# A change to a kernel

A Trainium2 kernel in Tile. Each change is traced through the code before it is run; then its result is given, and at the end why.

## The inputs

From the reference program:

~~~python
kernel_name = 'mk_gnn_ffn_d4_gnn_r16_bab3b4'
~~~

The reference program's inputs, by name, type and shape:

~~~text
x: float32 [625, 512]
src: int32 [20000]
dst: int32 [20000]
edge_attr_4: float32 [20000, 4]
edge_attr_8: float32 [20000, 8]
L0_gnn_W1: float32 [512, 512]
L0_gnn_b1: float32 [512]
L0_gnn_W2: float32 [512, 512]
L0_gnn_b2: float32 [512]
L0_ffn_Ws: float32 [512, 8]
L0_ffn_bs: float32 [8]
L0_ffn_W1: float32 [8, 512, 128]
L0_ffn_b1: float32 [8, 128]
L0_ffn_W2: float32 [8, 128, 512]
L0_ffn_b2: float32 [8, 512]
L1_gnn_W_up0: float32 [128, 128]
L1_gnn_W_up1: float32 [128, 128]
L1_gnn_W_mlp1: float32 [8, 64]
L1_gnn_W_mlp2: float32 [64, 64]
L1_gnn_W_mlp3: float32 [64, 64]
L1_gnn_W_mlp4: float32 [64, 512]
L1_gnn_W_out0: float32 [256, 128]
L1_gnn_W_out1: float32 [256, 128]
L1_ffn_W1: float32 [128, 512]
L1_ffn_b1: float32 [128]
L1_ffn_W2: float32 [128, 128]
L1_ffn_b2: float32 [128]
L1_ffn_W3: float32 [512, 128]
L1_ffn_b3: float32 [512]
L2_gnn_W: float32 [512, 1024]
L2_gnn_b: float32 [512]
L2_ffn_W_ih: float32 [4, 2048, 512]
L2_ffn_W_hh: float32 [4, 2048, 512]
L2_ffn_b_ih: float32 [4, 2048]
L2_ffn_b_hh: float32 [4, 2048]
L2_ffn_W_sel: float32 [4, 1536]
L2_ffn_b_sel: float32 [4]
L3_gnn_W_l: float32 [512, 512]
L3_gnn_b_l: float32 [512]
L3_gnn_W_r: float32 [512, 512]
L3_gnn_gamma: float32 [512]
L3_gnn_beta: float32 [512]
L3_ffn_w_q: float32 [512, 512]
L3_ffn_keys: float32 [8, 256, 2, 32]
L3_ffn_weight_down_embed: float32 [4096, 512]
L3_ffn_weight_up_embed: float32 [4096, 512]
~~~

## The kernel

This version passes the check below. Parts that the changes do not touch are left out, as marked.

~~~python
import math
from contextlib import ExitStack
import concourse.bass as bass
import concourse.tile as tile
from concourse import mybir
from concourse.bass import ds
from concourse.masks import make_identity
from concourse._compat import with_exitstack
F32 = mybir.dt.float32
BF16 = mybir.dt.bfloat16
F16 = mybir.dt.float16
I32 = mybir.dt.int32
# ... lines 13 to 15 left out
AX = mybir.AxisListType
PSUM = bass.MemoryType.PSUM
DRAM = bass.MemoryType.DRAM
PE = mybir.EngineType.PE
DVE = mybir.EngineType.DVE
N = 625
D = 512
P = 125
NT = N // P
# ... lines 25 to 32 left out
IGFO = [0, 2, 1, 3]
@with_exitstack
def kernel_body(ctx: ExitStack, tc: tile.TileContext, a: dict, out: bass.AP):
# ... lines 36 to 52 left out
    src_i = keep.tile([P, EJ], I32, name="src_i")
# ... lines 54 to 88 left out
    with tc.tile_pool(name="w0", bufs=1) as w0:
# ... lines 90 to 109 left out
        with tc.tile_pool(name="ab1", bufs=1) as ab1, tc.tile_pool(name="ab", bufs=4) as ab:
            dst_i = ab1.tile([P, EJ], I32, name="dst_i")
# ... lines 112 to 118 left out
            for o, w in HALVES:
                with tc.tile_pool(name="abps", bufs=1, space=PSUM) as abps:
                    acc = [abps.tile([P, w], F32, name=f"adj{i}") for i in range(NT)]
                    for j in range(EJ):
# ... lines 123 to 127 left out
                        for i in range(NT):
                            nc.tensor.matmul(acc[i], hs[:, tok(i)], hd,
                                             start=(j == 0), stop=(j == EJ - 1))
                    for i in range(NT):
                        nc.any.tensor_copy(adj[:, i, o:o + w], acc[i])
        with tc.tile_pool(name="l0", bufs=1) as l0, tc.tile_pool(name="l0w", bufs=2) as l0w, \
                tc.tile_pool(name="l0ps", bufs=2, space=PSUM) as psum:
            pc = psum.tile([P, NT], F32, name="cnt")
# ... lines 136 to 149 left out
            for i, (w, b) in enumerate(gw):
                aggregated(psum, nT, n)
                for t in range(NT):
                    ps = psum.tile([P, D], F32, name="mm")
# ... lines 154 to 162 left out
            for t in range(NT):
                nc.vector.tensor_tensor(adj[:, t, tok(t)], adj[:, t, tok(t)], ident[:P, :P],
                                        ALU.subtract)
                ps = psum.tile([P, P], F32, name="mm")
                nc.tensor.matmul(ps, icnt[:, t:t + 1].to_broadcast([P, P]), ident[:P, :P],
# ... lines 168 to 177 left out
            for t in range(NT):
                ps = psum.tile([P, 8], F32, name="cnt")
# ... lines 180 to 182 left out
                mx = l0w.tile([P, 1], F32, name="mx")
                nc.vector.tensor_reduce(mx, lg, AX.X, ALU.max, negate=True)
                ex = l0w.tile([P, 8], F32, name="ex")
                nc.scalar.activation(ex, lg, AF.Exp, bias=mx)
                sm = l0w.tile([P, 1], F32, name="sm")
                nc.vector.tensor_reduce(sm, ex, AX.X, ALU.add)
# ... lines 189 to 198 left out
            for e in range(8):
# ... lines 200 to 204 left out
                for t in range(NT):
                    ps = psum.tile([P, D], F32, name="mm")
                    product(ps, [(hT[:, tok(t)], fw2[:, e, :]),
                                 (ident[:8, e:e + 1].to_broadcast([8, P]), fb2)])
# ... lines 209 to 212 left out
    with tc.tile_pool(name="l1", bufs=1) as l1:
# ... lines 214 to 238 left out
        ends = l1.tile([1, 3, NT], I32, name="ends")
        with tc.tile_pool(name="l1u", bufs=1) as l1u, tc.tile_pool(name="l1uw", bufs=2) as l1uw, \
                tc.tile_pool(name="l1ups", bufs=2, space=PSUM) as psum:
# ... lines 242 to 244 left out
            for t in range(NT):
# ... lines 246 to 251 left out
                ps = psum.tile([P, 4, 128], F32, name="mm")
# ... lines 253 to 258 left out
            dg_i = l1u.tile([NG, EG * P], I32, name="dg_i")
            nc.sync.dma_start(dg_i, a["dst"].rearrange("(g e) -> g e", g=NG))
# ... lines 261 to 263 left out
            nc.vector.tensor_reduce(lh[:, 0:1], dg, AX.X, ALU.min)
            nc.vector.tensor_reduce(lh[:, 1:2], dg, AX.X, ALU.max)
# ... lines 266 to 275 left out
            fl = l1u.tile([1, 3, NT], F32, name="fl")
# ... lines 277 to 283 left out
            nc.vector.tensor_reduce(fl[:, 0, :], at_g, AX.X, ALU.min)
            nc.vector.tensor_scalar(fl[:, 0, :], fl[:, 0, :], float(NG), float(NG - 1), ALU.add,
# ... lines 286 to 289 left out
            nc.vector.tensor_reduce(fl[:, 1, :], at_g, AX.X, ALU.max)
            nc.vector.scalar_tensor_tensor(fl[:, 1, :], fl[:, 0, :], 1.0, fl[:, 1, :], ALU.add,
                                           ALU.max)
            nc.vector.tensor_scalar(fl[:, 2, :], fl[:, 0, :], float(2 * P), None, ALU.mult)
            nc.vector.tensor_scalar(fl[:, 0:2, :], fl[:, 0:2, :], float(EG), None, ALU.mult)
            nc.vector.tensor_copy(ends, fl)
        with tc.tile_pool(name="eg", bufs=2) as eg, \
                tc.tile_pool(name="emlp", bufs=4, space=PSUM) as emlp:
# ... lines 298 to 308 left out
        with tc.tile_pool(name="ed", bufs=1) as ed, \
                tc.tile_pool(name="eacc", bufs=1, space=PSUM) as eacc:
            acc = [[eacc.tile([P, 512], F32, name=f"acc{b}{k}") for k in range(2)]
# ... lines 312 to 314 left out
            hot = [ed.tile([P, P], F32, name=f"hot{b}") for b in range(2)]
# ... lines 316 to 320 left out
            who = ed.tile([P, EG], I32, name="who")
# ... lines 322 to 324 left out
            with tc.tile_critical(), ExitStack() as sems:
                te, ac, ve, gp = nc.tensor, nc.scalar, nc.vector, nc.gpsimd
                h3w = h3T.rearrange("p g e -> p (g e)")
                def semaphore(name):
                    return sems.enter_context(nc.semaphore(f"l1_{name}"))
                def take(engine, sem, n):
                    engine.wait_ge(sem, n).then_inc(sem, -n)
                p2d_t, p2d_s, p2a, p2e, e2p, a2p, a2p_h, d2a, d2p, d2d, d2g, g2g, g2d_arm = (semaphore(n) for n in (
                    "p2d_t", "p2d_s", "p2a", "p2e", "e2p", "a2p", "a2p_h", "d2a", "d2p", "d2d", "d2g", "g2g", "g2d_arm"))
                g2d = [semaphore(f"g2d{v}") for v in range(EG)]
                def loop(engine, kind, i):
                    cur, end = regs[kind]
                    engine.reg_load(cur, ends[0:1, 0, i:i + 1])
                    engine.reg_load(end, ends[0:1, 1, i:i + 1])
# ... lines 339 to 344 left out
                for i in range(NT):
                    name, only, cur, end = loop(gp, "g", i)
                    nc.br(name, engines=only)
                    with nc.body(name, valid_engines=only):
                        j = gp.snap(cur, min_val=0, max_val=EJ - EG)
                        for v in range(EG):
                            gp.tensor_copy(who[:, v:v + 1], src_i[:, ds(j + v, 1)]).wait_op(
                                d2g, v + 1, "sem-ge").then_inc(g2g, 1)
                            take(gp, g2g, 1)
# ... lines 354 to 359 left out
                        take(gp, d2g, EG)
                        gp.reg_add(cur, cur, EG)
                        gp.br_lt(cur, end, on_true=name, on_false=f"{name}_done")
                    nc.switch_bb(f"{name}_done")
                for i in range(NT):
                    name, only, cur, end = loop(ve, "d", i)
                    nc.br(name, engines=only)
                    with nc.body(name, valid_engines=only):
                        j = ve.snap(cur, min_val=0, max_val=EJ - EG)
                        for v in range(EG):
# ... lines 370 to 372 left out
                            ve.tensor_scalar(hot[b], nodes[:, tok(i)], dst_f[:, ds(j + v, 1)], None,
                                             ALU.is_equal).wait_op(p2d_s, v + 1, "sem-ge")
                            take(ve, g2d_arm, 1)
# ... lines 376 to 378 left out
                            ve.scalar_tensor_tensor(d2, se[v][:, 2, :], y[2], d1, ALU.mult,
                                                    ALU.add).wait_op(
                                d2d, 3 * v + 1, "sem-ge").then_inc(d2d, 1)
                            ve.tensor_tensor(
                                aw[b], tp[b][:, 0:256].rearrange("p (k v) -> p k v", k=2),
                                se[v][:, 0:1, :].to_broadcast([P, 2, 128]), ALU.mult).wait_op(
                                p2d_t, v + 1, "sem-ge").then_inc(d2a, 1)
                            ve.scalar_tensor_tensor(d3, se[v][:, 3, :], y[3], d2, ALU.mult,
                                                    ALU.add).wait_op(
                                d2d, 3 * v + 2, "sem-ge").then_inc(d2d, 1)
                            ve.scalar_tensor_tensor(
                                msg[b][1][:, 1:4, :],
                                tp[b][:, 256:384].unsqueeze(1).to_broadcast([P, 3, 128]), y[0],
                                se[v][:, 1:4, :], ALU.mult, ALU.mult).then_inc(d2g, 1)
                            ve.tensor_tensor(msg[b][1][:, 0, :], tp[b][:, 384:512], d3,
                                             ALU.mult).wait_op(
                                d2d, 3 * v + 3, "sem-ge").then_inc(d2p, 1)
                        take(ve, p2d_s, EG)
                        take(ve, p2d_t, EG)
                        take(ve, d2d, 3 * EG)
                        ve.reg_add(cur, cur, EG)
                        ve.br_lt(cur, end, on_true=name, on_false=f"{name}_done")
# ... lines 401 to 403 left out
                for i in range(NT):
                    name, only, cur, end = loop(ac, "a", i)
                    ac.reg_load(cg, ends[0:1, 2, i:i + 1])
                    nc.br(name, engines=only)
                    with nc.body(name, valid_engines=only):
                        j = ac.snap(cur, min_val=0, max_val=EJ - EG)
                        for v in range(EG):
# ... lines 411 to 416 left out
                            for m in range(4):
                                last = ac.activation(msg[b][0][:, m, :], aw[b][:, min(m, 1), :],
                                                     AF.Copy, scale=ea4[:, m, ds(j + v, 1)])
                                if m == 0:
                                    last.wait_op(d2a, v + 1, "sem-ge")
                            last.then_inc(a2p, 1)
                        take(ac, p2a, EG)
                        take(ac, d2a, EG)
                        ac.reg_add(cg, cg, 2 * P)
                        ac.reg_add(cur, cur, EG)
                        ac.br_lt(cur, end, on_true=name, on_false=f"{name}_done")
                    nc.switch_bb(f"{name}_done")
                    flat = [ms[k][:, i].rearrange("p m v -> p (m v)") for k in range(2)]
                    take(ac, p2e, 1)
                    ac.copy(flat[0], acc[i % 2][0])
                    ac.activation(flat[1][:, 0:128], acc[i % 2][1][:, 0:128], AF.Copy,
                                  scale=1.0 / math.sqrt(3.0))
                    ac.copy(flat[1][:, 128:512], acc[i % 2][1][:, 128:512]).then_inc(e2p, 1)
                def radial(v):
                    r = slice(64 * (v // 2), 64 * (v // 2) + 64)
                    mm = te.matmul(tp[v % 2], h3g[r, (v % 2) * P:(v % 2 + 1) * P], wm4[r, :],
                                   start=True, stop=True)
                    if v == 0:
                        mm.wait_op(a2p_h, 1, "sem-ge")
                    mm.then_inc(p2d_t, 1)
                def sums(i, v, n):
                    for k in range(2):
                        mm = te.matmul(acc[i % 2][k], hot[v % 2],
                                       msg[v % 2][k].rearrange("p m v -> p (m v)"), start=False,
                                       stop=False)
                        mm.wait_op(d2p if k else a2p, n, "sem-ge").then_inc(p2d_s if k else p2a, 1)
                te.sem_inc(p2d_s, 2)
                te.sem_inc(p2a, 2)
                for i in range(NT):
                    name, only, cur, end = loop(te, "p", i)
                    take(te, e2p, 1)
                    for k in range(2):
                        te.matmul(acc[i % 2][k], zb[:, 0:P], zb, start=True, stop=False)
# ... lines 455 to 458 left out
                    take(te, a2p, EG - 1)
                    take(te, a2p_h, 1)
                    take(te, d2p, EG - 1)
                    te.reg_add(cur, cur, EG)
                    te.br_lt(cur, end, on_true=name, on_false=f"{name}_last")
                    with nc.body(name, valid_engines=only):
# ... lines 465 to 469 left out
                        take(te, a2p, EG)
                        take(te, a2p_h, 1)
                        take(te, d2p, EG)
                        te.reg_add(cur, cur, EG)
                        te.br_lt(cur, end, on_true=name, on_false=f"{name}_last")
                    nc.switch_bb(f"{name}_last")
                    sums(i, EG - 1, 1)
                    take(te, a2p, 1)
                    take(te, d2p, 1)
                    for k in range(2):
                        mm = te.matmul(acc[i % 2][k], zb[:, 0:P], zb, start=False, stop=True)
                    mm.then_inc(p2e, 1)
        with tc.tile_pool(name="l1ow", bufs=2) as l1ow, \
                tc.tile_pool(name="l1ops", bufs=2, space=PSUM) as psum:
            scale = 1.0 / (math.sqrt(256.0) * 10.0)
            for t in range(NT):
# ... lines 486 to 493 left out
                ps = psum.tile([P, 4, 128], F32, name="mm")
# ... lines 495 to 501 left out
    with tc.tile_pool(name="w2", bufs=1) as w2:
        whh = w2.tile([128, 4 * 8192], F32, name="whh")
        steps = N - 1
        dt = 1.0 / steps
        with tc.tile_pool(name="rk", bufs=1) as rk, tc.tile_pool(name="rkw", bufs=3) as rkw:
# ... lines 507 to 515 left out
            for i in range(2):
                nc.sync.dma_start(b12[:, i:i + 1], a[f"L1_ffn_b{i + 1}"].unsqueeze(1))
# ... lines 518 to 520 left out
            nc.sync.dma_start(b3r, a["L1_ffn_b3"].unsqueeze(0))
# ... lines 522 to 528 left out
            with tc.tile_pool(name="rkps0", bufs=1, space=PSUM) as psum:
# ... lines 530 to 547 left out
            for t in vs:
                nc.vector.tensor_copy(t, v.to_broadcast([128, N]))
# ... lines 550 to 552 left out
            cnt = rk.tile([128, 1], F32, name="moved")
            flag = rk.tile([1, 1], I32, name="flag")
            with tc.tile_pool(name="rkps", bufs=1, space=PSUM) as psum:
                p2, p1 = ([psum.tile([128, 512], F32, name=f"{n}{i}") for i in range(3)]
                          for n in ("p2", "p1"))
                pf = psum.tile([1, 1], F32, name="pf")
                with tc.tile_critical(), ExitStack() as sems:
                    te, ac, ve = nc.tensor, nc.scalar, nc.vector
                    three = [PE, mybir.EngineType.Activation, DVE]
                    class Channel:
                        def __init__(self, name, reader):
                            self.sem = sems.enter_context(nc.semaphore(name))
                            self.reader, self.n = reader, 0
                        def mark(self, ins):
                            ins.then_inc(self.sem, 1)
                            self.n += 1
                            return self, self.n
                    def after(ins, token):
                        return ins.wait_op(token[0].sem, token[1], "sem-ge") if token else ins
                    def wait(engine, token):
                        return engine.wait_ge(token[0].sem, token[1])
                    channels = [Channel(f"rk_{n}", r) for n, r in (
                        ("a2p", te), ("p2a", ac), ("p2d", ve), ("d2a", ac), ("a2d", ve),
                        ("d2p", te), ("d2d", ve))]
                    a2p, p2a, p2d, d2a, a2d, d2p, d2d = channels
# ... lines 578 to 582 left out
                    with nc.body("rk_sweep", valid_engines=three):
                        ready = [None] * 3
                        for old, new in ((vs[0], vs[1]), (vs[1], vs[0])):
                            check = old is vs[1]
                            if check:
                                dd = d2d.mark(ve.tensor_tensor(
# ... lines 589 to 592 left out
                            for s in range(4):
                                got = []
                                for ch in chunks:
# ... lines 596 to 600 left out
                                    got.append(a2p.mark(after(g, ready[ch])))
                                got = [p2a.mark(after(te.matmul(
                                    p2[ch][:, 0:cw], w2T, gt[:, at(ch)], start=True, stop=True),
                                    got[ch])) for ch in chunks]
                                got = [(a2p if s < 3 else a2d).mark(after(ac.activation(
                                    ht[s][:, at(ch)], p2[ch][:, 0:cw], AF.Tanh, bias=b12[:, 1:2]),
                                    got[ch])) for ch in chunks]
                                if s < 3:
                                    got = [p2d.mark(after(te.matmul(
                                        p1[ch][:, 0:cw], w13, ht[s][:, at(ch)], start=True,
                                        stop=True), got[ch])) for ch in chunks]
                                    ready = [d2a.mark(after(ve.scalar_tensor_tensor(
# ... lines 613 to 619 left out
                                elif s == 2:
                                    sums = [d2d.mark(after(ve.scalar_tensor_tensor(
                                        st[:, at(ch)], ht[2][:, at(ch)], 2.0, ut[:, at(ch)],
                                        ALU.mult, ALU.add), sums[ch])) for ch in chunks]
                                elif s == 3:
                                    for ch in chunks:
                                        wait(ve, sums[ch])
                                        got[ch] = d2p.mark(after(ve.tensor_tensor(
                                            hs[:, at(ch)], st[:, at(ch)], ht[3][:, at(ch)],
                                            ALU.add), got[ch]))
                                    got = [p2d.mark(after(te.matmul(
                                        p1[ch][:, 0:cw], w13s, hs[:, at(ch)], start=True,
                                        stop=True), got[ch])) for ch in chunks]
                                    for ch in chunks:
                                        t = d2d.mark(after(ve.tensor_tensor_scan(
                                            new[:, at(ch, 1)], c3[:, 1:2].to_broadcast([128, cw]),
# ... lines 636 to 638 left out
                                if check and s == 0:
                                    dd = d2d.mark(after(ve.tensor_tensor(
                                        df, df, df, ALU.mult), dd))
                                elif check and s == 1:
                                    dd = d2p.mark(after(ve.scalar_tensor_tensor(
                                        big, big, 2.0 ** -40, df, ALU.max, ALU.is_lt,
                                        accum_out=cnt), dd))
                                elif check and s == 2:
                                    dd = p2d.mark(after(te.matmul(
                                        pf, cnt, ones[:, 0:1], start=True, stop=True), dd))
                                    dd = d2d.mark(after(ve.tensor_copy(flag, pf), dd))
                        d2p.mark(wait(ve, dd))
                        ready = d2a.mark(wait(ve, dd))
                        for c in channels:
                            c.reader.wait_ge(c.sem, c.n).then_inc(c.sem, -c.n)
                        for e, r in flags.items():
                            e.reg_load(r, flag[0:1, 0:1])
                            e.br_ne(r, 0, on_true="rk_sweep", on_false="rk_done")
                    nc.switch_bb("rk_done")
            with tc.tile_pool(name="rkps2", bufs=2, space=PSUM) as psum:
# ... lines 659 to 669 left out
                for t in range(NT):
                    ps = psum.tile([P, D], F32, name="mm")
# ... lines 672 to 674 left out
        with tc.tile_pool(name="l2", bufs=1) as l2, tc.tile_pool(name="l2w", bufs=2) as l2w, \
                tc.tile_pool(name="l2ps", bufs=2, space=PSUM) as psum:
# ... lines 677 to 679 left out
            nc.sync.dma_start(br, a["L2_gnn_b"].unsqueeze(0))
            for s in range(4):
                nc.sync.dma_start(whh[:, s * 8192:(s + 1) * 8192], a["L2_ffn_W_hhT"][s])
# ... lines 683 to 689 left out
            for t in range(NT):
                ps = psum.tile([P, D], F32, name="mm")
# ... lines 692 to 697 left out
        with tc.tile_pool(name="gxk", bufs=1) as gxk:
            nT = gxk.tile([128, NC, N], F32, name="nT")
            with tc.tile_pool(name="gxn", bufs=1) as gxn, \
                    tc.tile_pool(name="gxps0", bufs=2, space=PSUM) as psum:
# ... lines 702 to 704 left out
            with tc.tile_pool(name="gxw", bufs=2) as gxw, \
                    tc.tile_pool(name="gxps", bufs=3, space=PSUM) as psum:
# ... lines 707 to 722 left out
                for cb in range(16):
# ... lines 724 to 726 left out
                            "(c p) q -> p c q", p=128))
                    go = gxw.tile([128, N, 4], F32, name="go")
                    for b in range(4):
                        col = bi[:, cb * 4 + b:cb * 4 + b + 1]
                        for o, w in HALVES:
                            ps = psum.tile([128, w], F32, name="mm")
                            product(ps, [(wih[:, c, b * 128:(b + 1) * 128], nT[:, c, o:o + w])
                                         for c in range(NC)])
                            if o == 0:
                                nc.vector.tensor_scalar(go[:, o:o + w, b], ps, col, None, ALU.add)
                            else:
                                nc.scalar.activation(go[:, o:o + w, b], ps, AF.Identity, bias=col)
                    nc.scalar.dma_start(gx[:, cb], go)
        M, LC, CH = 8, (N - 1) // 8, 6
        with tc.tile_pool(name="ls", bufs=1) as ls, \
                tc.tile_pool(name="lsps", bufs=1, space=PSUM) as psum:
            xr = ls.tile([128, 8 * LC], F32, name="xr")
            nc.vector.memset(xr, 0.0)
            nc.sync.dma_start(xr[0:M], bass.AP(tensor=xl.tensor, offset=xl.offset + 8,
                                          ap=[[8 * LC, M], [1, 8 * LC]]))
            wsel = ls.tile([128, 8, 8], F32, name="wsel")
            nc.sync.dma_start(wsel, a["L2_ffn_W_selhc"])
            ring = ls.tile([128, 2, 16, M, CH, 4], F32, name="ring")
            seen = ls.tile([128, LC // CH, 2, 4 * M], F32, name="seen")
            cc = ls.tile([128, 8 * M + 1], F32, name="cc")
# ... lines 752 to 764 stand in the diff
            gm = ls.tile([128, 4, 4, 4, M], F32, name="gm")
            g2 = ls.tile([128, 2, 8 * M], F32, name="g2")
            gs = ls.tile([128, 16 * M], F32, name="gs")
            mx = ls.tile([M, 8], F32, name="mx")
            ix = ls.tile([M, 8], U32, name="ix")
            ix_f = ls.tile([M, 1], F32, name="ix_f")
# ... lines 771 to 780 stand in the diff
            nc.vector.memset(big, 0.0)
            moved = ls.tile([128, 1], F32, name="moved")
            nc.vector.memset(moved, 1.0)
            flag = ls.tile([1, 1], I32, name="flag")
            cell = ls.tile([M, 4, M], F32, name="cell")
            nc.gpsimd.iota(cell, pattern=[[1, 4], [0, M]], base=0, channel_multiplier=0,
                           allow_small_or_imprecise_dtypes=True)
# ... lines 788 to 803 stand in the diff
            s3 = [ls.tile([128, 4], F32, name=f"s3{i}") for i in range(3)]
            nc.scalar.activation(s3[0], g0[:, 0, :], AF.Sigmoid)
            nc.scalar.activation(s3[1], g0[:, 1, :], AF.Tanh)
            nc.vector.tensor_tensor(c0, s3[0], s3[1], ALU.mult)
            nc.scalar.activation(s3[1], c0, AF.Tanh)
            nc.scalar.activation(s3[2], g0[:, 3, :], AF.Sigmoid)
            nc.vector.tensor_tensor(h0, s3[1], s3[2], ALU.mult)
            nc.vector.tensor_copy(hall[:, 0, :], h0)
            nc.vector.tensor_copy(cs, c0.unsqueeze(2).to_broadcast([128, 4, M]))
            nc.vector.tensor_copy(h, h0.unsqueeze(2).to_broadcast([128, 4, M]))
            with tc.tile_critical(), ExitStack() as sems:
                def semaphore(name):
                    return sems.enter_context(nc.semaphore(f"ls_{name}"))
                def take(engine, sem, n):
                    engine.wait_ge(sem, n).then_inc(sem, -n)
                p2d, d2a, a2d, d2d, a2p, d2g, g2d, g2g = (semaphore(n) for n in (
                    "p2d", "d2a", "a2d", "d2d", "a2p", "d2g", "g2d", "g2g"))
                d2p_h, d2p_m, d2p_f, d2p_o = (semaphore(f"d2p_{n}") for n in "hmfo")
                p2d_e, d2p_e, d2a_e, d2g_e, d2s_e = (semaphore(f"{n}_e") for n in (
                    "p2d", "d2p", "d2a", "d2g", "d2s"))
                freed, filled, landed, s2d_e = (semaphore(n) for n in (
                    "freed", "filled", "landed", "s2d_e"))
                def back(engine, go_on, half, first, second, end):
                    if half == 0:
                        engine.br_eq(go_on, 0, on_true=end, on_false=second)
                    else:
                        engine.br_ne(go_on, 0, on_true=first, on_false=end)
                te = nc.tensor
# ... lines 832 to 837 stand in the diff
                    for k in ks:
# ... lines 839 to 851 stand in the diff
                    te.matmul(pl, ident[:, 0:M], xr[:, ds(step, 8)], start=True, stop=False)
                    for src, o, sem in ((cs, 4, a2p), (h, 0, d2p_h)):
                        for k in range(4):
                            mm = te.matmul(pl, src[:, k, :], wsel[:, o + k, :], start=False,
# ... lines 856 to 861 stand in the diff
                    with nc.body(f"ls_go{c}", valid_engines=only):
                        te.br_eq(hot_r, c, on_true=f"ls_hot{c}",
# ... lines 864 to 886 stand in the diff
                    nxt = f"ls_if{c + 1}" if c < 3 else "ls_back0"
                    if c:
# ... lines 889 to 896 stand in the diff
                        if c < 3:
                            te.br_eq(hot_r, c, on_true=f"ls_rest{c}", on_false=f"ls_back{c + 1}")
                        else:
                            te.br("ls_rest3")
                with nc.body("ls_next", valid_engines=only):
                    for sem in (d2p_h, d2p_m, d2p_f, d2p_o, a2p):
                        take(te, sem, 1)
                    te.reg_add(at, at, 8)
                    te.reg_add(left, left, -1)
                    te.br_ne(left, 0, on_true="ls_step", on_false="ls_chunk")
                with nc.body("ls_chunk", valid_engines=only):
                    te.matmul(pcnt, moved, ones[:, 0:1], start=True, stop=True).wait_op(
                        d2p_e, 1, "sem-ge").then_inc(p2d_e, 1)
                    te.reg_mov(left, CH)
                    te.reg_load(go_on, flag[0:1, 0:1]).wait_op(d2p_e, 2, "sem-ge")
                    te.reg_load(hot_r, hi[0:1, 0:1])
                    take(te, d2p_e, 2)
                    te.br_eq(go_on, 0, on_true="ls_end", on_false="ls_wrap")
                with nc.body("ls_wrap", valid_engines=only):
                    te.br_lt(at, 8 * LC, on_true="ls_step", on_false="ls_zero")
                with nc.body("ls_zero", valid_engines=only):
                    te.reg_mov(at, 0)
                    te.br("ls_step")
                nc.switch_bb("ls_end")
                ve = nc.vector
                hot_v, on_v, t_v, s_v, pass_v = (ve.alloc_register(f"ls_v{n}") for n in range(5))
                only_v = [DVE]
                hallv = hall[:, 1:N, :].rearrange("p (m r) b -> p r b m", m=M)
                seenv = seen.rearrange("p k s n -> p (k s n)")
                class Count:
                    n = 0
                def mark(ins):
                    ins.then_inc(d2d, 1)
                    Count.n += 1
                    return Count.n
# ... lines 932 to 953 stand in the diff
                    if u == CH - 1:
# ... lines 955 to 986 stand in the diff
                    mark(ve.tensor_tensor(hallv[:, ds(t + u, 1)].rearrange("p r b m -> p (r b) m"),
                                          *flat, ALU.mult))
                ve.sem_inc(d2p_h, 1)
                for r, v in ((hot_v, 0), (t_v, 0), (s_v, 0), (pass_v, 0)):
                    ve.reg_mov(r, v)
                ve.reg_mov(on_v, 1)
                ve.br_ne(on_v, 0, on_true="ls_v", on_false="ls_vend")
                with nc.body("ls_v", valid_engines=only_v):
                    Count.n = 0
                    for u in range(CH):
# ... lines 997 to 1003 stand in the diff
                s0 = ve.snap(s_v, min_val=0, max_val=(LC // CH - 1) * 8 * M)
                old = seenv[:, ds(s0, 8 * M)].rearrange("p (s k m) -> p s k m", s=2, m=M)
                with nc.body("ls_same", valid_engines=only_v):
                    s0 = ve.snap(s_v, min_val=0, max_val=(LC // CH - 1) * 8 * M)
                    old = seenv[:, ds(s0, 8 * M)].rearrange("p (s k m) -> p s k m", s=2, m=M)
                    d4, b4 = (t.rearrange("p s (k m) -> p s k m", m=M) for t in (df, big))
                    Count.n = 0
                    mark(ve.tensor_tensor(d4[:, 0], h, old[:, 0], ALU.subtract))
                    n = mark(ve.tensor_tensor(d4[:, 1], cs, old[:, 1], ALU.subtract))
                    mark(ve.scalar_tensor_tensor(b4[:, 1], cs, 2.0 ** -40, cs, ALU.mult,
                                                 ALU.mult))
                    n = mark(after(ve.tensor_tensor(df, df, df, ALU.mult), n))
                    n = mark(after(ve.scalar_tensor_tensor(
                        df, big, 2.0 ** -40, df, ALU.max, ALU.is_lt, accum_out=moved), n))
                    ve.wait_ge(d2d, n).then_inc(d2d, -n)
                    ve.br("ls_keep")
                with nc.body("ls_keep", valid_engines=only_v):
                    s0 = ve.snap(s_v, min_val=0, max_val=(LC // CH - 1) * 8 * M)
                    old = seenv[:, ds(s0, 8 * M)].rearrange("p (s k m) -> p s k m", s=2, m=M)
                    Count.n = 0
                    mark(ve.tensor_copy(old[:, 0], h))
                    n = mark(ve.tensor_copy(old[:, 1], cs))
                    ve.wait_ge(d2d, n).then_inc(d2d, -n)
                    ve.reg_add(t_v, t_v, CH)
                    ve.reg_add(s_v, s_v, 8 * M)
                    ve.br_lt(t_v, LC, on_true="ls_tell", on_false="ls_pass")
                with nc.body("ls_pass", valid_engines=only_v):
# ... lines 1031 to 1034 left out
                    for i, (state_of, first) in enumerate(((h, h0), (cs, c0))):
                        mark(ve.tensor_copy(state_of[:, :, 1:M], state[:, i, :, 0:M - 1]))
                        n = mark(ve.tensor_copy(state_of[:, :, 0:1], first.unsqueeze(2)))
# ... lines 1038 to 1042 left out
                with nc.body("ls_tell", valid_engines=only_v):
                    ve.sem_inc(d2p_e, 1)
                    take(ve, s2d_e, 1)
                    ve.tensor_copy(flag, pcnt).wait_op(p2d_e, 1, "sem-ge").then_inc(d2d, 1)
                    ve.wait_ge(d2d, 1).then_inc(d2p_e, 1)
                    for sem in (d2a_e, d2g_e, d2s_e):
                        ve.sem_inc(sem, 1)
                    take(ve, d2d, 1)
                    take(ve, p2d_e, 1)
                    ve.reg_load(on_v, flag[0:1, 0:1])
                    ve.reg_load(hot_v, hi[0:1, 0:1])
                    ve.br_ne(on_v, 0, on_true="ls_v", on_false="ls_vend")
# ... lines 1055 to 1060 left out
                with nc.body("ls_a", valid_engines=only_a):
                    for u in range(CH):
                        ac.activation(col["si"], col["gig"][:, 0:4 * M], AF.Sigmoid).wait_op(
                            d2a, 4 * u + 1, "sem-ge")
                        ac.activation(col["tg"], col["gig"][:, 4 * M:8 * M], AF.Tanh).then_inc(
                            a2d, 1)
                        ac.activation(ff[:, 1:8 * M:2], col["gf"], AF.Sigmoid).wait_op(
                            d2a, 4 * u + 2, "sem-ge").then_inc(a2d, 1)
                        ac.activation(col["tc"], cc[:, 1:8 * M + 1:2], AF.Tanh).wait_op(
                            d2a, 4 * u + 3, "sem-ge").then_inc(a2p, 1)
                        ac.activation(col["so"], col["go"], AF.Sigmoid).wait_op(
                            d2a, 4 * u + 4, "sem-ge").then_inc(a2d, 1)
                    take(ac, d2a, 4 * CH)
                    take(ac, d2a_e, 1)
                    ac.reg_load(on_a, flag[0:1, 0:1])
                    ac.br_ne(on_a, 0, on_true="ls_a", on_false="ls_aend")
# ... lines 1077 to 1081 left out
                gp.br_ne(on_g, 0, on_true="ls_g0", on_false="ls_gend")
                for half in range(2):
                    with nc.body(f"ls_g{half}", valid_engines=only_g):
                        take(gp, filled, 1)
                        n = 0
                        for u in range(CH):
                            for g in range(2):
                                for q in range(2):
                                    ins = gp.tensor_tensor(
# ... lines 1091 to 1093 left out
                                        mbx[:, :, q].unsqueeze(2).to_broadcast([128, 4, 4, M]),
                                        ALU.mult)
                                    ins.wait_op(d2g, u + 1, "sem-ge").then_inc(g2g, 1)
                                gv = gm[:, :, 2 * g:2 * g + 2].rearrange(
                                    "p c g b m -> p c (g b m)")
                                gp.tensor_tensor(g2, gv[:, 0:2], gv[:, 2:4], ALU.add).wait_op(
                                    g2g, n + 2, "sem-ge").then_inc(g2g, 1)
                                gp.tensor_tensor(
                                    gs[:, g * 8 * M:(g + 1) * 8 * M], g2[:, 0], g2[:, 1],
                                    ALU.add).wait_op(g2g, n + 3, "sem-ge").then_inc(g2d, 1)
# ... lines 1104 to 1106 left out
                        take(gp, d2g, CH)
                        take(gp, d2g_e, 1)
                        gp.reg_load(on_g, flag[0:1, 0:1])
# ... lines 1110 to 1115 left out
                def fill(half, r):
                    for c in range(16):
                        sy.dma_start(ring[:, half, c].rearrange("p m r b -> p m (r b)"),
                                     gxv[:, c, :, ds(r, 4 * CH)]).then_inc(landed, 16)
                    take(sy, landed, 16 * 16)
# ... lines 1121 to 1123 left out
                sy.reg_mov(next_s, 4 * CH)
                sy.reg_mov(on_s, 1)
                sy.br_ne(on_s, 0, on_true="ls_s1", on_false="ls_send")
                for half in (1, 0):
                    with nc.body(f"ls_s{half}", valid_engines=only_s):
                        fill(half, sy.snap(next_s, min_val=0, max_val=4 * (LC - CH)))
                        sy.reg_add(next_s, next_s, 4 * CH)
                        sy.br_lt(next_s, 4 * LC, on_true=f"ls_sw{half}", on_false=f"ls_sz{half}")
# ... lines 1132 to 1134 left out
                    with nc.body(f"ls_sw{half}", valid_engines=only_s):
                        take(sy, freed, 1)
                        take(sy, d2s_e, 1)
                        sy.reg_load(on_s, flag[0:1, 0:1]).then_inc(s2d_e, 1)
                        back(sy, on_s, 1 - half, "ls_s1", "ls_s0", "ls_send")
                nc.switch_bb("ls_send")
    with tc.tile_pool(name="l3", bufs=1) as l3:
# ... lines 1142 to 1156 left out
        with tc.tile_pool(name="l3g", bufs=1) as l3g, tc.tile_pool(name="l3w", bufs=2) as l3w, \
                tc.tile_pool(name="l3ps", bufs=2, space=PSUM) as psum:
            for t in range(NT):
                ps = psum.tile([P, 4, 128], F32, name="mm")
# ... lines 1161 to 1197 left out
            for t in range(NT):
                ps = psum.tile([P, NC, 128], F32, name="mm")
# ... lines 1200 to 1203 left out
        with tc.tile_pool(name="pr", bufs=1) as pr, tc.tile_pool(name="prw", bufs=2) as prw, \
                tc.tile_pool(name="prps", bufs=2, space=PSUM) as psum:
# ... lines 1206 to 1217 left out
            for t in range(NT):
# ... lines 1219 to 1224 left out
                for h in range(8):
# ... lines 1226 to 1242 left out
                    nc.vector.tensor_tensor(sc, v0.unsqueeze(2).to_broadcast([P, 16, 16]),
                                            f0.unsqueeze(1).to_broadcast([P, 16, 16]), ALU.add)
# ... lines 1245 to 1256 left out
                    nc.vector.scalar_tensor_tensor(ex, rest, BIG, ex, ALU.is_equal, ALU.mult,
                                                   accum_out=sm)
# ... lines 1259 to 1271 left out
def _layout(inputs):
    import numpy as np
    g = {k: np.asarray(v) for k, v in inputs.items()}
    as_is = ["x", "dst", "L0_gnn_W1", "L0_gnn_b1", "L0_gnn_W2", "L0_gnn_b2",
# ... lines 1276 to 1281 left out
    o["srcT"], o["dstT"] = (g[k].reshape(EJ, P).T for k in ("src", "dst"))
# ... lines 1283 to 1288 left out
    whh = g["L2_ffn_W_hh"].reshape(4, 4, 4, 128, 4, 4, 32)[:, IGFO]
    o["L2_ffn_W_hhT"] = whh.transpose(0, 4, 6, 5, 2, 1, 3).reshape(4, 128, 8192)
# ... lines 1291 to 1319 left out
~~~

## The check

Each version is built for the chip and then run in the instruction-level simulator with its race detector on. The run must end, and the outputs must be finite and agree with the reference within bounds. A version can fail by a data race, a semaphore race, a deadlock, NaN or inf, wrong values, a read of memory that it has not written, or a refusal by the build. The simulator fills memory that was never written with NaN and refuses most reads of bytes that still belong to an earlier tile. Tile gives a tile its slot at its first write; tiles of one tag take their slots in the order in which the code first writes them, while other ready work may be reordered; a deadlock over slots is found when the kernel is built.

## Change 1, to the kernel above

~~~diff
--- before.py
+++ after.py
@@ -752,13 +752,10 @@
             cs = cc[:, 1:8 * M + 1].rearrange("p (k m two) -> p k m two", k=4, two=2)[:, :, :, 0]
             ff = ls.tile([128, 8 * M], F32, name="ff")
             nc.vector.memset(ff, 0.0)
-            hh = ls.tile([128, 4, 2 * M], F32, name="hh")
-            hm = ls.tile([128, 4, 4, 2 * M], F32, name="hm")
-            nc.vector.memset(hh, 0.0)
-            nc.vector.memset(hm, 0.0)
-            h = hh[:, :, 0:M]
+            h = ls.tile([128, 4, M], F32, name="h")
+            hm = ls.tile([128, 4, 4, M], F32, name="hm")
             col = {n: ls.tile([128, w], F32, name=n) for n, w in
-                   (("tig", 256), ("tf", 128), ("to", 128), ("gig", 8 * M), ("gf", 4 * M),
+                   (("tig", 256), ("tf", 128), ("to", 128), ("tx", 512), ("gig", 8 * M), ("gf", 4 * M),
                     ("go", 4 * M), ("si", 4 * M), ("tg", 4 * M), ("tc", 4 * M), ("so", 4 * M))}
             mbx = ls.tile([128, 4, 4, M], F32, name="mbx")
             hot_m = ls.tile([128, M], F32, name="hot_m")
@@ -771,10 +768,11 @@
             md = ls.tile([M, 4, M], F32, name="md")
             cnt = ls.tile([1, 8], F32, name="cnt")
             nc.vector.memset(cnt, -1.0)
+            nc.vector.memset(cnt[:, 4:5], 1.0)
             hx, hi = ls.tile([1, 8], F32, name="hx"), ls.tile([1, 8], U32, name="hi")
             hi_f = ls.tile([1, 1], F32, name="hi_f")
-            fl_f = ls.tile([1, 8], F32, name="fl")
-            fl = fl_f.bitcast(I32)
+            fl = ls.tile([1, 8], F32, name="fl")
+            cells = ls.tile([1, 1], F32, name="cells")
             state = ls.tile([128, 2, 4, M], F32, name="state")
             df = ls.tile([128, 2, 4 * M], F32, name="df")
             big = ls.tile([128, 2, 4 * M], F32, name="big")
@@ -788,16 +786,24 @@
             cell0 = ls.tile([1, 4], F32, name="cell0")
             nc.gpsimd.iota(cell0, pattern=[[1, 4]], base=0, channel_multiplier=0,
                            allow_small_or_imprecise_dtypes=True)
-            cold = ls.tile([1, 4], F32, name="cold")
-            nc.vector.tensor_scalar(cold, cell0, 0.0, None, ALU.is_gt)
+            bit = ls.tile([1, 4], F32, name="bit")
+            for c in range(4):
+                nc.vector.memset(bit[:, c:c + 1], 2.0 ** c)
+            cold = ls.tile([1, 5], F32, name="cold")
+            nc.vector.memset(cold[:, 4:5], 2.0 ** 23)
+            nc.vector.tensor_copy(cold[:, 0:4], bit)
+            nc.vector.memset(cold[:, 0:1], 0.0)
             pl = psum.tile([M, 8], F32, name="pl")
             mb = psum.tile([128, 4, M], F32, name="mb")
             pcnt = psum.tile([1, 1], F32, name="pcnt")
             pig = psum.tile([128, 512], F32, name="pig")
             pf = psum.tile([128, 512], F32, name="pf")
             po = psum.tile([128, 512], F32, name="po")
-            for t in (pig, pf, po):
+            px = psum.tile([128, 512], F32, name="px")
+            for t in (pig, pf, po, px):
                 nc.vector.memset(t, 0.0)
+            zero = ls.tile([1, 512], BF16, name="zero")
+            nc.vector.memset(zero, 0.0)
             g0 = ls.tile([128, 4, 4], F32, name="g0")
             nc.sync.dma_start(g0, gx[:, 0:4, 0, :])
             c0, h0 = ls.tile([128, 4], F32, name="c0"), ls.tile([128, 4], F32, name="h0")
@@ -832,6 +838,7 @@
                 at, left, any_r, hot_r, go_on = (te.alloc_register(f"ls_{n}") for n in (
                     "at", "left", "any", "hot", "go_on"))
                 in_c = [te.alloc_register(f"ls_in{c}") for c in range(4)]
+                none = 0x4B000000
                 only = [PE]
                 def gates(c, lhs, dst, o, w, ks, first, last):
                     mms = []
@@ -839,13 +846,18 @@
                         for j in range(4):
                             p0 = c * 8192 + (k * 4 + j) * 512 + o
                             mms.append(te.matmul(
-                                dst[32 * j:32 * j + 2 * M, 0:w], lhs[:, k, :], whh[:, p0:p0 + w],
+                                dst[32 * j:32 * j + M, 0:w], lhs[:, k, :], whh[:, p0:p0 + w],
                                 start=(first and k == 0), stop=(last and k == 3),
                                 tile_position=(0, 32 * j)))
                     return mms
                 te.reg_mov(at, 0)
                 te.reg_mov(left, CH)
                 te.reg_mov(hot_r, 0)
+                def others(start):
+                    for j in range(4):
+                        mm = te.matmul(px[32 * j:32 * j + M], zero[:, 0:M], zero, start=start,
+                                       stop=not start, tile_position=(0, 32 * j))
+                    return mm
                 te.br_ne(left, 0, on_true="ls_step", on_false="ls_end")
                 with nc.body("ls_step", valid_engines=only):
                     step = te.snap(at, min_val=0, max_val=8 * (LC - 1))
@@ -856,6 +868,8 @@
                                            stop=(o == 0 and k == 3))
                             if k == 0:
                                 mm.wait_op(sem, 1, "sem-ge")
+                        if o:
+                            others(True)
                     mm.then_inc(p2d, 1)
                     te.br_eq(hot_r, 0, on_true="ls_hot0", on_false="ls_go1")
                 for c in range(1, 4):
@@ -864,23 +878,24 @@
                                  on_false=f"ls_go{c + 1}" if c < 3 else "ls_hot0")
                 for c in range(4):
                     with nc.body(f"ls_hot{c}", valid_engines=only):
-                        gates(c, hh, pig, 0, 256, (0, 1), True, False)
+                        gates(c, h, pig, 0, 256, (0, 1), True, False)
                         te.matmul(mb.rearrange("p c m -> p (c m)"), ones[0:M, :],
                                   md.rearrange("p c m -> p (c m)"), start=True, stop=True).wait_op(
                             d2p_m, 1, "sem-ge").then_inc(p2d, 1)
-                        gates(c, hh, pig, 0, 256, (2,), True, False)
-                        gates(c, hh, pf, 256, 128, range(3), True, False)
-                        gates(c, hh, po, 384, 128, (0,), True, False)
-                        te.reg_load(any_r, fl[0:1, 4:5]).wait_op(d2p_f, 1, "sem-ge")
-                        te.br_eq(any_r, 0, on_true=f"ls_rest{c}", on_false="ls_more")
+                        gates(c, h, pig, 0, 256, (2,), True, False)
+                        gates(c, h, pf, 256, 128, range(3), True, False)
+                        gates(c, h, po, 384, 128, (0,), True, False)
+                        te.reg_load(any_r, cells.bitcast(I32)).wait_op(d2p_f, 1, "sem-ge")
+                        te.br_eq(any_r, none, on_true=f"ls_rest{c}", on_false="ls_more")
                     with nc.body(f"ls_rest{c}", valid_engines=only):
+                        others(False).then_inc(p2d, 1)
                         for dst, o, w, ks in ((pig, 0, 256, (3,)), (pf, 256, 128, (3,)),
                                               (po, 384, 128, (1, 2, 3))):
-                            gates(c, hh, dst, o, w, ks, True, True)[-1].then_inc(p2d, 1)
+                            gates(c, h, dst, o, w, ks, True, True)[-1].then_inc(p2d, 1)
                         te.br("ls_next")
                 with nc.body("ls_more", valid_engines=only):
-                    for k in range(4):
-                        te.reg_load(in_c[k], fl[0:1, k:k + 1])
+                    for c in range(4):
+                        te.reg_alu(in_c[c], any_r, 1 << c, ALU.bitwise_and)
                     te.wait_ge(d2p_o, 1)
                     te.br_eq(in_c[0], 0, on_true="ls_if1", on_false="ls_add0")
                 for c in range(4):
@@ -889,8 +904,7 @@
                         with nc.body(f"ls_if{c}", valid_engines=only):
                             te.br_eq(in_c[c], 0, on_true=nxt, on_false=f"ls_add{c}")
                     with nc.body(f"ls_add{c}", valid_engines=only):
-                        for dst, o, w in ((pig, 0, 256), (pf, 256, 128), (po, 384, 128)):
-                            gates(c, hm[:, c], dst, o, w, range(4), False, False)
+                        gates(c, hm[:, c], px, 0, 512, range(4), False, False)
                         te.br(nxt)
                 for c in range(4):
                     with nc.body(f"ls_back{c}", valid_engines=only):
@@ -932,22 +946,21 @@
                 def after(ins, n, sem=None):
                     return ins.wait_op(sem or d2d, n, "sem-ge")
                 def step(u):
-                    n = mark(after(ve.max(mx, pl), 5 * u + 1, p2d))
+                    n = mark(after(ve.max(mx, pl), 6 * u + 1, p2d))
                     n = mark(after(ve.max_index(ix, mx, pl), n))
                     n = mark(after(ve.tensor_copy(ix_f, ix[:, 0:1]), n))
                     after(ve.scalar_tensor_tensor(
                         md, cell, ix_f, ident[0:M, 0:M].unsqueeze(1).to_broadcast([M, 4, M]),
                         ALU.is_equal, ALU.mult), n).then_inc(d2p_m, 1)
                     n = mark(after(ve.tensor_copy(
-                        mbx, mb.unsqueeze(2).to_broadcast([128, 4, 4, M])), 5 * u + 2, p2d))
+                        mbx, mb.unsqueeze(2).to_broadcast([128, 4, 4, M])), 6 * u + 2, p2d))
                     ve.wait_ge(d2d, n).then_inc(d2g, 1)
                     n = mark(ve.tensor_reduce(cnt[:, 0:4], mbx[0:1, :, 0, :], AX.X, ALU.add))
-                    n = mark(after(ve.scalar_tensor_tensor(fl_f[:, 0:4], cnt[:, 0:4], 0.0, cold,
-                                                           ALU.is_gt, ALU.mult), n))
-                    after(ve.tensor_reduce(fl_f[:, 4:5], fl_f[:, 0:4], AX.X, ALU.max),
-                          n).then_inc(d2p_f, 1)
+                    after(ve.scalar_tensor_tensor(
+                        fl[:, 0:5], cnt[:, 0:5], 0.0, cold, ALU.is_gt, ALU.mult,
+                        accum_out=cells), n).then_inc(d2p_f, 1)
                     ve.tensor_tensor(
-                        hm[:, :, :, M:2 * M], h.unsqueeze(1).to_broadcast([128, 4, 4, M]),
+                        hm, h.unsqueeze(1).to_broadcast([128, 4, 4, M]),
                         mbx, ALU.mult).then_inc(d2p_o, 1)
                     mark(ve.tensor_copy(hot_m, mbx.rearrange("p c g m -> p (c g m)")[:, ds(ve.snap(
                         hot_v, min_val=0, max_val=3) * (4 * M), M)]))
@@ -955,32 +968,34 @@
                         n = mark(ve.max(hx, cnt))
                         n = mark(after(ve.max_index(hi, hx, cnt), n))
                         n = mark(after(ve.tensor_copy(hi_f, hi[:, 0:1]), n))
-                        mark(after(ve.tensor_scalar(cold, cell0, hi_f, None, ALU.not_equal), n))
+                        mark(after(ve.scalar_tensor_tensor(cold[:, 0:4], cell0, hi_f, bit,
+                                                           ALU.not_equal, ALU.mult), n))
+                    tx = col["tx"].rearrange("p (k r) -> p k r", r=32)
                     def gate(name, acc, w, o, p):
                         k = w // 32
-                        t, g = (col[f"{x}{name}"] for x in "tg")
-                        tv = t.rearrange("p (k r) -> p k r", r=32)
+                        t, g = (col[f"{q}{name}"] for q in "tg")
                         hot = hot_m.bitcast(I32)
-                        n = mark(after(ve.transpose(t, acc[:, 0:w]), 5 * u + p, p2d))
+                        n = mark(after(ve.transpose(t, acc[:, 0:w]), 6 * u + p, p2d))
                         if name != "o":
                             ve.wait_ge(g2d, 2 * u + (1 if name == "ig" else 2))
                         n = mark(after(ve.copy_predicated(
-                            tv[:, :, M:2 * M], hot.unsqueeze(1).to_broadcast([128, k, M]),
-                            tv[:, :, 0:M]), n))
+                            tx[:, o:o + k, 0:M], hot.unsqueeze(1).to_broadcast([128, k, M]),
+                            t.rearrange("p (k r) -> p k r", r=32)[:, :, 0:M]), n))
                         ins = ve.tensor_tensor(g.rearrange("p (k m) -> p k m", m=M),
-                                               tv[:, :, M:2 * M],
+                                               tx[:, o:o + k, 0:M],
                                                gs[:, o * M:(o + k) * M].rearrange(
                                                    "p (k m) -> p k m", m=M), ALU.add)
                         after(ins, n).then_inc(d2a, 1)
-                    gate("ig", pig, 256, 0, 3)
-                    gate("f", pf, 128, 8, 4)
+                    mark(after(ve.transpose(col["tx"], px), 6 * u + 3, p2d))
+                    gate("ig", pig, 256, 0, 4)
+                    gate("f", pf, 128, 8, 5)
                     mark(after(ve.tensor_tensor(cc[:, 2:8 * M + 1:2], col["si"], col["tg"],
                                                 ALU.mult), 3 * u + 1, a2d))
                     n = Count.n
                     ve.wait_ge(d2d, n)
                     after(ve.tensor_tensor_scan(cc[:, 0:8 * M], ff, cc[:, 1:8 * M + 1], 0.0,
                                                 ALU.mult, ALU.add), 3 * u + 2, a2d).then_inc(d2a, 1)
-                    gate("o", po, 128, 12, 5)
+                    gate("o", po, 128, 12, 6)
                     flat = [col[x].rearrange("p (b m) -> p b m", m=M) for x in ("so", "tc")]
                     after(ve.tensor_tensor(h, *flat, ALU.mult), 3 * u + 3, a2d).then_inc(d2p_h, 1)
                     t = ve.snap(t_v, min_val=0, max_val=LC - CH)
@@ -997,7 +1012,7 @@
                         step(u)
                     steps_n = Count.n
                     ve.wait_ge(d2d, steps_n).then_inc(d2d, -steps_n)
-                    take(ve, p2d, 5 * CH)
+                    take(ve, p2d, 6 * CH)
                     take(ve, a2d, 3 * CH)
                     take(ve, g2d, 2 * CH)
                     ve.br_lt(pass_v, 1, on_true="ls_keep", on_false="ls_same")
~~~

### Trace

1. Hunks in order.
- Tiles: `hh` [128,4,16] becomes `h` [128,4,8]; `hm` halves; `tx` [128,512] is added; two memsets go.
- `cnt[:, 4:5]` is set to 1.0; `fl` loses its bitcast; `cells` [1,1] appears.
- `bit` [1,4] appears; `cold` grows to [1,5]; PSUM `px` and bf16 `zero` [1,512] appear.
- PE constant `none`; `gates` writes M rows per quadrant instead of 2M.
- `others(start)` writes `px`; its True form goes into `ls_step`, its False form into `ls_rest{c}` with a `p2d` increment.
- `any_r` comes from `cells`; `in_c` comes from `reg_alu`; the adds go into `px` at width 512.
- DVE: `p2d` thresholds go from 5u to 6u; `accum_out=cells`; `hm` is written whole; `cold` is updated with `bit`; `px` is transposed to `tx`; the predicated copy targets `tx`; `take(ve, p2d, 6 * CH)`.

2. Space. The PSUM pool has bufs=1 with `pl`, `mb`, `pcnt`, `pig`, `pf`, `po`, `px`: seven banks of eight. In SBUF `tx` adds 2048 B and `zero` 1024 B; `hm` gives back 512 and `hh` 128, with the small tiles adding tens of bytes. Growth is about 2.4 KiB; the full total cannot be formed because lines of `keep` are left out.

3. Do the first reads of unmemset tiles find data? `h` is written by `nc.vector.tensor_copy(h, h0.unsqueeze(2)...)` over [128,4,8] before the critical section. `hm` is written whole by the DVE product, and PE reads it only after `te.wait_ge(d2p_o, 1)`. `tx` is written whole by the transpose before `copy_predicated`. `px` is memset on all 128 partitions, so the transpose finds rows 8 to 31 of each quadrant defined. `fl[:, 5:8]` is never read. Nothing is left unwritten.

4. PE increments of `p2d` in a step: the last `pl` matmul (1), `mb` (2), `others(False)` (3), `pig` (4), `pf` (5), `po` (6). DVE waits: `6 * u + 1` for `pl`, +2 for `mb`, +3 for `px`, then gates with p=4, 5, 6. At u=0 these are 1..6, at u=3 19..24, at u=5 31..36, and `take(ve, p2d, 6 * CH)` removes 36. Both routes out of `ls_hot{c}` end in `ls_rest{c}`, so each step has exactly six. The counts agree.

5. Can `others(True)` overwrite `px` while DVE still transposes the previous step's? It stands after the `cs` matmuls, whose first one waits `a2p` ≥ 1. `a2p` comes from the ACT Tanh of `cc`, which waits d2a 4u+3, given by the scan. The scan follows `ve.wait_ge(d2d, n)`, where n is later than the mark of the `px` transpose. `ls_next` takes one `a2p` per step, so a leftover does not satisfy the next wait, given one initial increment in lines left out. The read of `px` therefore ends before the write, and no bank collision arises between them.

6. Written bits in `px`. `others(True)` with start clears and sets all 512 columns in quadrants 0 to 3, writing zero on rows 32j..32j+7. The matmul is K=1: lhsT `zero[:, 0:8]`, rhs [1,512], both bf16, output [8,512] F32, one bank. The adds use start=False and accumulate. The Trainium skill's PSUM page says bits are per quadrant and column, and each j has its own quadrant, so no start clears another's sum. `others(False)` adds zero and closes. Its increment is on the j=3 matmul; the skill's TensorE page says matmuls complete in program order, so the earlier adds have landed too. The `pl` group is open meanwhile, but in another bank.

7. Are the row tiles a hazard? The zero matmuls take row 0, the gate matmuls K=128 from row 0; both start at row position 0, with `tile_position=(0, 32 * j)`. The two are not different row tiles of one tiling mode. Output start partitions 0, 32, 64, 96 match the column position.

8. Layout of `px`. `gates(c, hm[:, c], px, 0, 512, ...)` reads `whh` from c*8192+(k*4+j)*512, width 512; for c=3, k=3, j=3 that ends at 32768, the tensor's width. Columns 0:256 are ig, 256:384 f, 384:512 o. After 32×32 transposes `tx` has 16 blocks: ig uses 0:8, f 8:12, o 12:16, matching o=0, 8, 12 with k=8, 4, 4. `t` blocks have the hot result in 0:M. The predicated copy puts hot columns over the others, and the remainder are masked sums from `hm`. For a lane in a non-hot cell 2, `hm[:, 2]` has its h, all other cells give zero: right value.

9. The bit code. With the hot cell 0, `cold` is [0,2,4,8,2^23]. `cnt[4]`=1.0 > 0 gives 2^23 always. Does the accumulator add? The softmax use with `accum_out=sm` and the `moved` count both rely on a sum. So `cells` is 8388608 + mask, mask ≤ 15, exact, with pattern 0x4B000000 | mask. `none` is 0x4B000000; `1 << c` extracts the bit. With cells 1 and 3 occupied: mask 10, in_c = 0, 2, 0, 8. Correct. Whether `br_eq` takes so large an immediate, and the argument order of `reg_alu`, the Trainium skill does not say.

10. Does `cnt[4]`=1.0 disturb the hot choice? `ve.max(hx, cnt)` now sees 1.0 at index 4. Eight lanes over four cells give a maximum of at least 2, provided the chosen index is below 4; that rests on logits whose preparation is left out. With indices in range, `hi` stays 0..3 and `hot_v` stays inside max_val=3.

11. DVE ordering around `cold`. The stt that reads `cold` now increments `d2p_f`, not `d2d`. At u=5 the write of `cold[:, 0:4]` waits n, the mark of `hi_f`, issued later on the strict FIFO queue, behind a chain of three completed instructions. The earlier reader is finished. The next chunk's reader comes after `ve.wait_ge(d2d, steps_n)`. `cold[:, 4:5]` is not touched by the update, so 2^23 remains.

12. `cells` reuse. The load on PE waits `d2p_f`, then PE issues `ls_rest` and the next `pl` and `mb`. DVE writes `cells` again only behind p2d 6(u+1)+2. `fl` write-after-write is ordered the same way. `hm` is rewritten behind the same wait, after PE's adds. `h` is rewritten after the `po` wait 6u+6, later than every matmul on `h`. Each reuse has a chain.

13. Operand rules: `tensor_tensor` and `copy_predicated` inputs are SBUF at partition 0; the transpose has one PSUM input, F32 to F32. `cells.bitcast(I32)` is [1,1], 4 bytes. `hm` operands broadcast to [128,4,4,8] on both sides. `others` is defined before its first call, and the loop variable `c` in `ls_more` is rebound afterwards.

14. Weighing. The riskiest new access is the early clearing of `px` by `others(True)`; it is closed by `mm.wait_op(sem, 1, "sem-ge")` with sem=a2p, behind the scan's `ve.wait_ge(d2d, n)`. Residual doubts are the immediate in `br_eq`, `reg_alu`, and the unseen space total. No fault follows from the printed lines, so a pass is the forecast.

Verdict before the run: it passes the check (chance of passing: 80 in 100).

### Result

The version passed the check. It also gave the right result on a Trainium2 chip.

## Why change 1 passed

A near version failed with a data race:

~~~text
PsumBankConflict: PSUM bank conflict (core 0): PE WRITE(px_6719) and the earlier DVE READ(px_6719) both use PSUM bank 6, partitions 0-31, and nothing orders them: the earlier instruction is DVE instruction #2504 and engine PE is only synchronized with DVE instructions through #2502.
Prior Instruction I-7108 : DVE StreamTranspose wait:S[ls_p2d]>=3 out=[dt.float32@tx_6668_set:[[512, 128], [1, 512]]] in=[dt.float32@px_6719_set:[[512, 128], [1, 512]]]  update:S[ls_d2d]++1
[cut]
~~~

From that version to this one:

~~~diff
--- before.py
+++ after.py
@@ -861,5 +861,4 @@
                 te.br_ne(left, 0, on_true="ls_step", on_false="ls_end")
                 with nc.body("ls_step", valid_engines=only):
-                    others(True)
                     step = te.snap(at, min_val=0, max_val=8 * (LC - 1))
                     te.matmul(pl, ident[:, 0:M], xr[:, ds(step, 8)], start=True, stop=False)
@@ -870,4 +869,6 @@
                             if k == 0:
                                 mm.wait_op(sem, 1, "sem-ge")
+                        if o:
+                            others(True)
                     mm.then_inc(p2d, 1)
                     te.br_eq(hot_r, 0, on_true="ls_hot0", on_false="ls_go1")
~~~

The new bank `px` is read by DVE early in a step, `mark(after(ve.transpose(col["tx"], px), 6 * u + 3, p2d))`, and zeroed again by PE for the next step. In this version `if o: others(True)` follows the `cs` matmuls, the first of which waits for `a2p`. That increment comes from the Tanh of `cc`, which waits for `d2a` 4u+3, the scan's increment. The scan stands behind `ve.wait_ge(d2d, n)`, with n above the transpose's mark, so the transpose has completed before PE writes.

The near version has `others(True)` first in `ls_step`, ahead of that wait. Its message names PE WRITE(px_6719) against the StreamTranspose waiting `S[ls_p2d]>=3`, DVE #2504, with PE synchronized only through #2502. That last one is likely the `hm` product behind `d2p_o`, two DVE instructions before the transpose. `ls_next` also takes `d2p_o`, which reaches no further than that product, and the `a2p` that the current step had already used, so it orders PE behind nothing later.

The deciding rule is that two engines may not touch one PSUM bank and quadrant unordered. The message and the Trainium skill's PSUM page both give it. The chain of waits comes from the code.

The trace in hindsight. The forecast was right, and step 5 decided it, tracing `a2p` back to the scan's `d2d` wait. One slip is in step 13: "`hm` operands broadcast to [128,4,4,8] on both sides". Only `h` is broadcast; `mbx` already has that shape. The recount gives 36 `p2d` increments for six steps, mask 10 for cells 1 and 3, and a `whh` end at 32768, as written. Step 5's initial `a2p` increment, step 10's index range and step 2's space total rested on left-out lines. The pass settles the doubts of step 9 on the `br_eq` immediate and `reg_alu`, and the space total. The index range is shown only for the inputs run.

To carry over. When a matmul that clears a PSUM accumulator is added to a pipelined loop, follow the waits ahead of it on PE back to the other engine and check that one of them covers the previous trip's read of that bank. A wait placed after the clear, or a take of a token whose increment came before that read, does not cover it.
